# Narrower pairwise-product matmuls, and earlier, separately counted loads of the last-layer weights and biases

A Trainium2 kernel in raw Bass, reviewed for correctness before it was run.

## The reference

~~~python
import numpy as np
import jax
import jax.numpy as jnp
def _softmax(x, axis=-1):
    return jax.nn.softmax(x, axis=axis)
def _gelu(x):
    return jax.nn.gelu(x, approximate=True)
def _silu(x):
    return jax.nn.silu(x)
def _sigmoid(x):
    return jax.nn.sigmoid(x)
def _layernorm(x, axis=-1, eps=1e-05):
    m = jnp.mean(x, axis=axis, keepdims=True)
    v = jnp.var(x, axis=axis, keepdims=True)
    return (x - m) / jnp.sqrt(v + eps)
def _scatter_add(tgt, idx, src, axis=0):
    return tgt.at[idx].add(src)
def _segment_sum(src, seg, n):
    return jax.ops.segment_sum(src, seg, n)
kernel_name = 'mk_dlrm_tower_d1_rec_r8_f8fbd5'
def setup_inputs(seed: int=0):
    np.random.seed(seed)
    _w = jnp.asarray
    def _rec_inputs():
        import jax
        import jax.numpy as jnp
        _tk = jax.random.key(seed)
        ids = jnp.stack([jax.random.randint(jax.random.fold_in(_tk, 200 + f), (512,), 0, v, jnp.int32) for f, v in enumerate([1000, 1250, 12500, 125000, 1250, 1000, 1250, 1250, 1000, 12500, 1250, 12500, 1000, 12500, 12500, 1000, 12500, 12500, 12500, 1000, 1250, 1000, 1250, 1250, 1000, 1250])], axis=1)
        tbl_0 = 0.05 * jax.random.normal(jax.random.fold_in(_tk, 500 + 0), (1000, 128), jnp.float32)
        tbl_1 = 0.05 * jax.random.normal(jax.random.fold_in(_tk, 500 + 1), (1250, 128), jnp.float32)
        tbl_2 = 0.05 * jax.random.normal(jax.random.fold_in(_tk, 500 + 2), (12500, 128), jnp.float32)
        tbl_3 = 0.05 * jax.random.normal(jax.random.fold_in(_tk, 500 + 3), (125000, 128), jnp.float32)
        tbl_4 = 0.05 * jax.random.normal(jax.random.fold_in(_tk, 500 + 4), (1250, 128), jnp.float32)
        tbl_5 = 0.05 * jax.random.normal(jax.random.fold_in(_tk, 500 + 5), (1000, 128), jnp.float32)
        tbl_6 = 0.05 * jax.random.normal(jax.random.fold_in(_tk, 500 + 6), (1250, 128), jnp.float32)
        tbl_7 = 0.05 * jax.random.normal(jax.random.fold_in(_tk, 500 + 7), (1250, 128), jnp.float32)
        tbl_8 = 0.05 * jax.random.normal(jax.random.fold_in(_tk, 500 + 8), (1000, 128), jnp.float32)
        tbl_9 = 0.05 * jax.random.normal(jax.random.fold_in(_tk, 500 + 9), (12500, 128), jnp.float32)
        tbl_10 = 0.05 * jax.random.normal(jax.random.fold_in(_tk, 500 + 10), (1250, 128), jnp.float32)
        tbl_11 = 0.05 * jax.random.normal(jax.random.fold_in(_tk, 500 + 11), (12500, 128), jnp.float32)
        tbl_12 = 0.05 * jax.random.normal(jax.random.fold_in(_tk, 500 + 12), (1000, 128), jnp.float32)
        tbl_13 = 0.05 * jax.random.normal(jax.random.fold_in(_tk, 500 + 13), (12500, 128), jnp.float32)
        tbl_14 = 0.05 * jax.random.normal(jax.random.fold_in(_tk, 500 + 14), (12500, 128), jnp.float32)
        tbl_15 = 0.05 * jax.random.normal(jax.random.fold_in(_tk, 500 + 15), (1000, 128), jnp.float32)
        tbl_16 = 0.05 * jax.random.normal(jax.random.fold_in(_tk, 500 + 16), (12500, 128), jnp.float32)
        tbl_17 = 0.05 * jax.random.normal(jax.random.fold_in(_tk, 500 + 17), (12500, 128), jnp.float32)
        tbl_18 = 0.05 * jax.random.normal(jax.random.fold_in(_tk, 500 + 18), (12500, 128), jnp.float32)
        tbl_19 = 0.05 * jax.random.normal(jax.random.fold_in(_tk, 500 + 19), (1000, 128), jnp.float32)
        tbl_20 = 0.05 * jax.random.normal(jax.random.fold_in(_tk, 500 + 20), (1250, 128), jnp.float32)
        tbl_21 = 0.05 * jax.random.normal(jax.random.fold_in(_tk, 500 + 21), (1000, 128), jnp.float32)
        tbl_22 = 0.05 * jax.random.normal(jax.random.fold_in(_tk, 500 + 22), (1250, 128), jnp.float32)
        tbl_23 = 0.05 * jax.random.normal(jax.random.fold_in(_tk, 500 + 23), (1250, 128), jnp.float32)
        tbl_24 = 0.05 * jax.random.normal(jax.random.fold_in(_tk, 500 + 24), (1000, 128), jnp.float32)
        tbl_25 = 0.05 * jax.random.normal(jax.random.fold_in(_tk, 500 + 25), (1250, 128), jnp.float32)
        _rk = jax.random.fold_in(_tk, 7)
        r_dense_x = -0.000514642 + 1.00011 * jax.random.normal(jax.random.fold_in(_rk, 101), (512, 128), jnp.float32)
        W_top1 = 0.0456912 * jax.random.normal(jax.random.fold_in(_tk, 801), (479, 512), jnp.float32)
        W_top2 = 0.0441942 * jax.random.normal(jax.random.fold_in(_tk, 802), (512, 256), jnp.float32)
        W_top3 = 0.0625 * jax.random.normal(jax.random.fold_in(_tk, 803), (256, 1), jnp.float32)
        b_top1 = jnp.zeros((512,), jnp.float32)
        b_top2 = jnp.zeros((256,), jnp.float32)
        return (r_dense_x, ids, tbl_0, tbl_1, tbl_2, tbl_3, tbl_4, tbl_5, tbl_6, tbl_7, tbl_8, tbl_9, tbl_10, tbl_11, tbl_12, tbl_13, tbl_14, tbl_15, tbl_16, tbl_17, tbl_18, tbl_19, tbl_20, tbl_21, tbl_22, tbl_23, tbl_24, tbl_25, W_top1, b_top1, W_top2, b_top2, W_top3)
    r_dense_x, ids, tbl_0, tbl_1, tbl_2, tbl_3, tbl_4, tbl_5, tbl_6, tbl_7, tbl_8, tbl_9, tbl_10, tbl_11, tbl_12, tbl_13, tbl_14, tbl_15, tbl_16, tbl_17, tbl_18, tbl_19, tbl_20, tbl_21, tbl_22, tbl_23, tbl_24, tbl_25, W_top1, b_top1, W_top2, b_top2, W_top3 = _rec_inputs()
    def _L0_rec_setup():
        import jax, jax.numpy as jnp
        import numpy as np
        F = 26
        D = 128
        B = 2048
        _TRIU_I, _TRIU_J = np.triu_indices(F + 1, k=1)
        _TRIU_I = jnp.asarray(_TRIU_I)
        _TRIU_J = jnp.asarray(_TRIU_J)
        key = jax.random.key(seed)
        k1, k2 = jax.random.split(key)
        sparse_x = jax.random.normal(k1, (B, F, D), dtype=jnp.float32)
        dense_x = jax.random.normal(k2, (B, D), dtype=jnp.float32)
        return {'sparse_x': sparse_x, 'dense_x': dense_x}
    _L0_rec_all = _L0_rec_setup()
    _L0_rec_in = {k: v for k, v in _L0_rec_all.items() if k in ()}
    del _L0_rec_all
    return {'r_dense_x': r_dense_x, 'ids': ids, 'tbl_0': tbl_0, 'tbl_1': tbl_1, 'tbl_2': tbl_2, 'tbl_3': tbl_3, 'tbl_4': tbl_4, 'tbl_5': tbl_5, 'tbl_6': tbl_6, 'tbl_7': tbl_7, 'tbl_8': tbl_8, 'tbl_9': tbl_9, 'tbl_10': tbl_10, 'tbl_11': tbl_11, 'tbl_12': tbl_12, 'tbl_13': tbl_13, 'tbl_14': tbl_14, 'tbl_15': tbl_15, 'tbl_16': tbl_16, 'tbl_17': tbl_17, 'tbl_18': tbl_18, 'tbl_19': tbl_19, 'tbl_20': tbl_20, 'tbl_21': tbl_21, 'tbl_22': tbl_22, 'tbl_23': tbl_23, 'tbl_24': tbl_24, 'tbl_25': tbl_25, 'W_top1': W_top1, 'b_top1': b_top1, 'W_top2': W_top2, 'b_top2': b_top2, 'W_top3': W_top3}
def reference(r_dense_x, ids, tbl_0, tbl_1, tbl_2, tbl_3, tbl_4, tbl_5, tbl_6, tbl_7, tbl_8, tbl_9, tbl_10, tbl_11, tbl_12, tbl_13, tbl_14, tbl_15, tbl_16, tbl_17, tbl_18, tbl_19, tbl_20, tbl_21, tbl_22, tbl_23, tbl_24, tbl_25, W_top1, b_top1, W_top2, b_top2, W_top3):
    import jax
    import jax.numpy as jnp
    def _L0_rec_ref(sparse_x, dense_x):
        import jax, jax.numpy as jnp
        import numpy as np
        F = 26
        D = 128
        B = 2048
        _TRIU_I, _TRIU_J = np.triu_indices(F + 1, k=1)
        _TRIU_I = jnp.asarray(_TRIU_I)
        _TRIU_J = jnp.asarray(_TRIU_J)
        combined = jnp.concatenate([sparse_x, dense_x[:, None, :]], axis=1)
        interact = jnp.einsum('bfd,bgd->bfg', combined, combined)
        return interact[:, _TRIU_I, _TRIU_J]
    e = jnp.stack([tbl_0[ids[:, 0]], tbl_1[ids[:, 1]], tbl_2[ids[:, 2]], tbl_3[ids[:, 3]], tbl_4[ids[:, 4]], tbl_5[ids[:, 5]], tbl_6[ids[:, 6]], tbl_7[ids[:, 7]], tbl_8[ids[:, 8]], tbl_9[ids[:, 9]], tbl_10[ids[:, 10]], tbl_11[ids[:, 11]], tbl_12[ids[:, 12]], tbl_13[ids[:, 13]], tbl_14[ids[:, 14]], tbl_15[ids[:, 15]], tbl_16[ids[:, 16]], tbl_17[ids[:, 17]], tbl_18[ids[:, 18]], tbl_19[ids[:, 19]], tbl_20[ids[:, 20]], tbl_21[ids[:, 21]], tbl_22[ids[:, 22]], tbl_23[ids[:, 23]], tbl_24[ids[:, 24]], tbl_25[ids[:, 25]]], axis=1)
    z = _L0_rec_ref(e, r_dense_x)
    z = z.reshape(z.shape[0], -1)
    h = jnp.concatenate([z, r_dense_x], axis=1)
    h = jnp.maximum(h @ W_top1 + b_top1, 0.0)
    h = jnp.maximum(h @ W_top2 + b_top2, 0.0)
    y = h @ W_top3
    return y
_drawn_inputs = setup_inputs
def setup_inputs(seed=0):
    import zlib
    import numpy as np
    out = dict(_drawn_inputs(seed))
    spreads = {'b_top1': (0.0, 0.1), 'b_top2': (0.0, 0.1)}
    factors = {}
    for name, (base, spread) in spreads.items():
        noise = np.random.default_rng([zlib.crc32(name.encode()), seed]).standard_normal(out[name].shape)
        drawn = base * np.exp(spread * noise) if base else spread * noise
        out[name] = jnp.asarray(drawn.astype(out[name].dtype))
    for name, factor in factors.items():
        out[name] = (out[name] * factor).astype(out[name].dtype)
    return out
~~~

## The kernel before

This version passed the check below.

~~~python
from contextlib import ExitStack
import concourse.bass as bass
from concourse import mybir
F32 = mybir.dt.float32
F32R = mybir.dt.float32r
I32 = mybir.dt.int32
ALU = mybir.AluOpType
ACT = mybir.ActivationFunctionType
P = 128
B, D = 512, 128
FIELDS = 26
VECS = FIELDS + 1
QUAD = 32
TILES = B // P
PICKED = [0, 5, 8, 12, 15, 19, 21]
SMALL = 1000
ROWS_EACH = 8
SP_ROWS = SMALL // ROWS_EACH
PARTS = 2
GATHERED = [f for f in range(FIELDS) if f not in PICKED]
K = len(PICKED)
ORDER = [FIELDS] + PICKED + GATHERED
AHEAD = K + 1
BLOCKS = [list(range(k, min(k + 4, VECS))) for k in range(AHEAD, VECS, 4)]
NB = len(BLOCKS)
FIRST = ([("lookup", k) for k in range(3)] + [("block", 0), ("lookup", 3), ("block", 1), ("block", 2), ("lookup", 4), ("block", 3)]
         + [("lookup", k) for k in range(5, K - 1)] + [("block", k) for k in range(4, NB)] + [("lookup", K - 1)])
GROUP = P // QUAD
GROUPS = P // GROUP
STEPS = (VECS + GROUP - 1) // GROUP
COLS = STEPS * GROUP
SPARE = QUAD - VECS
XROWS = GROUP * SPARE * STEPS
FILL = 8
FILLS = GROUPS // FILL
BY_DVE = ROWS_EACH - 1
WARM = 10
TP = 3
N1, N2 = 512, 256
C1, C2 = N1 // P, N2 // P
def build(nc, x_t, ids, picked_ids, picked_tables, tables, w1, b1, w2, b2, w3, out):
    ids_v = ids.rearrange("(p t) f -> p t f", t=TILES)
    with ExitStack() as ctx:
        def sb(name, shape, dt=F32):
            return ctx.enter_context(nc.sbuf_tensor(name, shape, dt))
        def pb(name, shape):
            return ctx.enter_context(nc.psum_tensor(name, shape, F32))
        def sem(name):
            return ctx.enter_context(nc.semaphore(name))
        row_no = sb("row_no", [P, ROWS_EACH])
        last_row = sb("last_row", [P, 1])
        off = sb("off", [P, 2, B])
        ids_all = sb("ids_all", [P, K, B], I32)
        tbl = sb("tbl", [P, K, ROWS_EACH, D])
        hot = sb("hot", [P, 2, ROWS_EACH, B], F32R)
        part = sb("part", [P, 2, PARTS, ROWS_EACH, D], F32R)
        found = sb("found", [D, AHEAD, B])
        ident = sb("ident", [P, P])
        idx = sb("idx", [P, 2, FIELDS], I32)
        rows = sb("rows", [P, VECS - AHEAD, D])
        xt = sb("xt", [D, P, QUAD])
        zt = sb("zt", [P, STEPS, P])
        w1_sb = sb("w1_sb", [P, STEPS, N1])
        w2_sb = sb("w2_sb", [P, C1, N2])
        w3_sb = sb("w3_sb", [P, C2])
        b1_sb = sb("b1_sb", [P, C1])
        b2_sb = sb("b2_sb", [P, C2])
        h1 = sb("h1", [P, C1, P])
        h2 = sb("h2", [P, C2, P])
        y_sb = sb("y_sb", [P, TILES])
        tp = pb("tp", [P, TP, 4, P])
        gram = pb("gram", [P, 2, FILL, P])
        ps2 = pb("ps2", [P, 4, P])
        def lookup_bank(k):
            return gram[:, (k + K) % 2, 0:4, :].rearrange("d a b -> d (a b)")
        def chunk(c):
            return gram[:, c // 2, 4 * (c % 2), :]
        s_pool = sem("pool_cleared")
        s_zero = sem("ident_zeroed")
        s_ident = sem("ident_ready")
        s_no = sem("row_no_ready")
        s_pad = sem("pads_zeroed")
        s_ids = [sem(f"picked_ids_in_{k}") for k in range(K)]
        s_tbl = [sem(f"picked_table_in_{k}") for k in range(K)]
        s_hot = sem("one_hot_ready")
        s_off = sem("distance_ready")
        s_last = sem("last_one_hot_ready")
        s_hi = sem("high_part_ready")
        s_lo = sem("low_part_ready")
        s_look = sem("looked_up")
        s_found = sem("found_copied")
        s_idx = [sem(f"idx_in_{i}") for i in range(2)]
        s_dense = sem("dense_in")
        s_spare = sem("spare_rows_in")
        s_rows = [sem(f"rows_in_{k}") for k in range(NB)]
        s_w1 = sem("w1_in")
        s_w2 = sem("w2_in")
        s_tr = [sem(f"transposed_{k}") for k in range(NB)]
        s_warm = sem("warmed_up")
        s_xt = sem("xt_blocks_ready")
        s_xp = sem("xt_picked_ready")
        s_gram = sem("gram_ready")
        s_za = sem("z_copied_act")
        s_zv = sem("z_copied_dve")
        s_l1 = sem("layer1_ready")
        s_h1 = sem("h1_ready")
        s_l2 = sem("layer2_ready")
        s_h2 = sem("h2_ready")
        s_l3 = sem("layer3_ready")
        s_y = sem("y_ready")
        s_out = sem("out_written")
        block = ctx.enter_context(nc.Block())
        gathers = [16 * len(blk) for blk in BLOCKS]
        def xt_block(eng, copy, t, k):
            blk = BLOCKS[k]
            eng.wait_ge(s_tr[k], t + 2)
            copy(xt[:, :, blk[0]:blk[-1] + 1], tp[:, k % TP, 0:len(blk), :].rearrange("d f b -> d b f")
                 ).then_inc(s_xt, 1)
        def z_copies(copy, f, samples, done):
            b0 = GROUP * FILL * f
            for s in samples:
                for q in range(GROUP):
                    last = copy(
                        zt[QUAD * q:QUAD * q + VECS, :, b0 + s:b0 + GROUP * FILL:GROUP].rearrange("p j g -> p g j"),
                        gram[QUAD * s:QUAD * s + VECS, f % 2, :, s * COLS + q:(s + 1) * COLS:GROUP])
            last.then_inc(done, 1)
        def picked_id_loads(eng, k):
            eng.dma_start(ids_all[:, k, :],
                          picked_ids[k:k + 1, :].to_broadcast([P, B])).then_inc(s_ids[k], 16)
        def picked_table_loads(eng, k):
            eng.dma_start(tbl[0:SP_ROWS, k],
                          picked_tables[k].rearrange("(p c) d -> p c d", c=ROWS_EACH)).then_inc(s_tbl[k], 16)
        def spare_rows(eng, t):
            n = SPARE * STEPS
            for q in range(GROUP):
                eng.dma_start(zt[QUAD * q + VECS:QUAD * (q + 1), :, :],
                              x_t[n * q:n * (q + 1), t, :].rearrange("(i j) b -> i j b", j=STEPS)
                              ).then_inc(s_spare, 16)
        @block.sync
        def _(sp):
            def row_ids(t):
                sp.dma_start(idx[:, t % 2, :], ids_v[:, t, :]).then_inc(s_idx[t % 2], 16)
            row_ids(0)
            picked_table_loads(sp, 0)
            for k in range(1, K):
                picked_id_loads(sp, k)
                picked_table_loads(sp, k)
            row_ids(1)
            sp.dma_start(found[:, 0, :], x_t[0:D].rearrange("d t b -> d (t b)")).then_inc(s_dense, 16)
            for t in range(1, TILES):
                if t + 1 < TILES:
                    for k in range(NB):
                        sp.wait_ge(s_rows[k], gathers[k] * t)
                    row_ids(t + 1)
                if t == 1:
                    spare_rows(sp, 0)
                    for j in range(STEPS):
                        sp.dma_start(w1_sb[:, j, :], w1[:, j, :]).then_inc(s_w1, 16)
                    sp.dma_start(w2_sb[:, :, :], w2.rearrange("(c p) n -> p c n", p=P)).then_inc(s_w2, 16)
                    sp.dma_start(w3_sb[:, :], w3).then_inc(s_w2, 16)
                    sp.dma_start(b1_sb[:, :], b1).then_inc(s_w2, 16)
                    sp.dma_start(b2_sb[:, :], b2).then_inc(s_w2, 16)
                sp.wait_ge(s_l1, C1 * t)
                spare_rows(sp, t)
            sp.wait_ge(s_y, TILES + 1)
            sp.dma_start(out.rearrange("(p t) o -> p (t o)", t=TILES), y_sb[:, :]).then_inc(s_out, 16)
            sp.wait_ge(s_out, 16)
        @block.gpsimd
        def _(pool):
            pool.iota(row_no[:, :], [[1, ROWS_EACH]], base=0, channel_multiplier=ROWS_EACH,
                      allow_small_or_imprecise_dtypes=True).then_inc(s_no, 1)
            pool.iota(last_row[:, :], [[1, 1]], base=1 - ROWS_EACH, channel_multiplier=-ROWS_EACH,
                      allow_small_or_imprecise_dtypes=True).then_inc(s_no, 1)
            pool.memset(ident[:, :], 0.0).then_inc(s_zero, 1)
            pool.wait_ge(s_zero, 1)
            pool.affine_select(out=ident[:, :], in_=ident[:, :], compare_op=ALU.not_equal, fill=1.0,
                               base=0, pattern=[[-1, P]], channel_multiplier=1).then_inc(s_ident, 1)
            with pool.Fori(0, TILES // 2) as pair:
                for i in range(2):
                    t = 2 * pair + i
                    pool.wait_ge(s_idx[i], 16 * pair + 16)
                    for k, blk in enumerate(BLOCKS):
                        pool.wait_ge(s_tr[k], t + 1)
                        pool.sem_inc(s_pool, 1)
                        for p in blk:
                            f = ORDER[p]
                            pool.indirect_dma_start(
                                rows[:, p - AHEAD, :], None, tables[f][:, :],
                                bass.IndirectOffsetOnAxis(ap=idx[:, i, f:f + 1], axis=0),
                            ).then_inc(s_rows[k], 16)
        @block.scalar
        def _(act):
            def copy(dst, src):
                return act.activation(dst, src, ACT.Copy)
            def high_part(k):
                act.wait_ge(s_tbl[k], 16)
                if k >= 2:
                    act.wait_ge(s_look, k - 1)
                copy(part[0:SP_ROWS, k % 2, 0], tbl[0:SP_ROWS, k]).then_inc(s_hi, 1)
            def last_one_hot(k):
                act.wait_ge(s_ids[k], 16)
                act.activation(off[0:SP_ROWS, k % 2, :], ids_all[0:SP_ROWS, k, :], ACT.Square,
                               bias=last_row[0:SP_ROWS, :]).then_inc(s_off, 1)
                act.wait_ge(s_off, k + 1)
                if k >= 2:
                    act.wait_ge(s_look, k - 1)
                act.activation(hot[0:SP_ROWS, k % 2, BY_DVE, :], off[0:SP_ROWS, k % 2, :], ACT.Relu,
                               bias=1.0, scale=-1.0).then_inc(s_last, 1)
            picked_id_loads(act, 0)
            act.wait_ge(s_no, 2)
            act.sem_inc(s_h1, 1)
            act.sem_inc(s_y, 1)
            for k in range(2):
                last_one_hot(k)
                high_part(k)
            for what, k in FIRST:
                if what == "block":
                    xt_block(act, copy, 0, k)
                    continue
                act.wait_ge(s_look, k + 1)
                if k == K - 1:
                    copy(xt[:, :, K], lookup_bank(k)[:, 0:P]).then_inc(s_xp, 1)
                copy(found[:, k + 1, :], lookup_bank(k)).then_inc(s_found, 1)
                if k == K - 2:
                    act.wait_ge(s_found, K - 1)
                    act.wait_ge(s_dense, 16)
                    copy(xt[:, :, 0:K].rearrange("d b k -> d k b"), found[:, 0:K, 0:P])
                if k + 2 < K:
                    high_part(k + 2)
                    last_one_hot(k + 2)
            act.wait_ge(s_found, K)
            act.wait_ge(s_dense, 16)
            act.wait_ge(s_w2, 64)
            def ahead(t):
                copy(xt[:, :, 0:AHEAD].rearrange("d b k -> d k b"),
                     found[:, :, bass.ds(t * P, P)]).then_inc(s_xp, 1)
            def tile(t, last):
                for f in range(FILLS):
                    act.wait_ge(s_gram, FILLS * t + (f + 1))
                    z_copies(copy, f, (0, 1), s_za)
                if not last:
                    ahead(t + 1)
                for c in range(C1):
                    act.wait_ge(s_l1, C1 * t + (c + 1))
                    act.activation(h1[:, c, :], chunk(c), ACT.Relu, bias=b1_sb[:, c:c + 1]).then_inc(s_h1, 1)
                act.wait_ge(s_l2, t + 1)
                for c in range(C2):
                    act.activation(h2[:, c, :], ps2[:, c, :], ACT.Relu, bias=b2_sb[:, c:c + 1]).then_inc(s_h2, 1)
                act.wait_ge(s_l3, t + 1)
                copy(y_sb[:, bass.ds(t, 1)], ps2[:, C2, 0:1]).then_inc(s_y, 1)
            with act.Fori(0, TILES - 1) as t:
                tile(t, False)
            tile(TILES - 1, True)
        @block.vector
        def _(dve):
            dve.memset(xt[:, :, VECS:QUAD], 0.0).then_inc(s_pad, 1)
            dve.wait_ge(s_no, 1)
            def one_hot(k):
                dve.wait_ge(s_ids[k], 16)
                if k >= 2:
                    dve.wait_ge(s_look, k - 1)
                for c in range(BY_DVE):
                    made = dve.tensor_scalar(hot[0:SP_ROWS, k % 2, c, :], ids_all[0:SP_ROWS, k, :],
                                             row_no[0:SP_ROWS, c:c + 1], None, ALU.is_equal)
                    if c in (BY_DVE // 2, BY_DVE - 1):
                        made.then_inc(s_hot, 1)
            def low_part(k):
                dve.wait_ge(s_hi, k + 1)
                dve.tensor_tensor(part[0:SP_ROWS, k % 2, 1], tbl[0:SP_ROWS, k], part[0:SP_ROWS, k % 2, 0],
                                  ALU.subtract).then_inc(s_lo, 1)
            def z_fills(t):
                for f in range(FILLS):
                    dve.wait_ge(s_gram, FILLS * t + (f + 1))
                    z_copies(dve.tensor_copy, f, (2, 3), s_zv)
            def tile(t):
                dve.wait_ge(s_gram, FILLS * t)
                for k in range(NB):
                    xt_block(dve, dve.tensor_copy, t, k)
                dve.wait_ge(s_l1, C1 * t)
                z_fills(t)
            for k in range(K):
                one_hot(k)
                low_part(k)
            z_fills(0)
            with dve.Fori(1, TILES) as t:
                tile(t)
        @block.tensor
        def _(pe):
            for k in range(NB):
                pe.sem_inc(s_tr[k], 1)
            def lookup(k):
                i = k % 2
                if k >= 2:
                    pe.wait_ge(s_found, k - 1)
                for n, ready in enumerate((s_hi, s_lo)):
                    pe.wait_ge(ready, k + 1)
                    for c in range(ROWS_EACH):
                        if n == 0 and c in (0, BY_DVE // 2 + 1):
                            pe.wait_ge(s_hot, 2 * k + (1 if c == 0 else 2))
                        if n == 0 and c == BY_DVE:
                            pe.wait_ge(s_last, k + 1)
                        last = pe.matmul(lookup_bank(k), part[0:SP_ROWS, i, n, c, :], hot[0:SP_ROWS, i, c, :],
                                         start=n == 0 and c == 0, stop=n == PARTS - 1 and c == ROWS_EACH - 1)
                last.then_inc(s_look, 1)
            def transposes(t, k, follows):
                pe.wait_ge(s_rows[k], gathers[k] * t + gathers[k])
                if k >= TP:
                    pe.wait_ge(s_xt, NB * t + (k - TP + 1))
                elif follows:
                    pe.wait_ge(s_xt, NB * t)
                for i, p in enumerate(BLOCKS[k]):
                    last = pe.transpose(tp[:, k % TP, i, :], rows[:, p - AHEAD, :], ident[:, :])
                last.then_inc(s_tr[k], 1)
            def products(t, f):
                if f >= 2:
                    for done in (s_za, s_zv):
                        pe.wait_ge(done, FILLS * t + (f - 1))
                else:
                    pe.wait_ge(s_h1, C1 * t + 1)
                for g in range(FILL):
                    b0 = (f * FILL + g) * GROUP
                    last = pe.matmul(
                        gram[:, f % 2, g, 0:GROUP * COLS].rearrange("p (s v) -> p s v", s=GROUP),
                        xt[:, b0:b0 + GROUP, :].rearrange("d s v -> d (s v)"),
                        xt[:, b0:b0 + GROUP, 0:COLS], start=True, stop=True)
                last.then_inc(s_gram, 1)
            def layer1(c):
                for j in range(STEPS):
                    last = pe.matmul(chunk(c), w1_sb[:, j, c * P:(c + 1) * P], zt[:, j, :],
                                     start=j == 0, stop=j == STEPS - 1)
                last.then_inc(s_l1, 1)
            def layer2(t, j):
                pe.wait_ge(s_h1, C1 * t + (j + 2))
                for c in range(C2):
                    last = pe.matmul(ps2[:, c, :], w2_sb[:, j, c * P:(c + 1) * P], h1[:, j, :],
                                     start=j == 0 and c == 0, stop=j == C1 - 1, skip_group_check=True)
                if j == C1 - 1:
                    last.then_inc(s_l2, 1)
            def layer3(t):
                pe.wait_ge(s_h2, C2 * t + C2)
                for c in range(C2):
                    last = pe.matmul(ps2[:, C2, 0:1], h2[:, c, :], w3_sb[:, c:c + 1],
                                     start=c == 0, stop=c == C2 - 1)
                last.then_inc(s_l3, 1)
            def open_products(t):
                pe.wait_ge(s_xt, NB * t + NB)
                pe.wait_ge(s_xp, t + 1)
                products(t, 0)
            def layers(t, following):
                steps = iter(following)
                for _ in range(TP):
                    next(steps, None)
                pe.wait_ge(s_spare, 16 * GROUP * t + 16 * GROUP)
                for done in (s_za, s_zv):
                    pe.wait_ge(done, FILLS * t + FILLS)
                layer1(0)
                layer1(1)
                pe.wait_ge(s_y, t + 1)
                for j in range(2, C1):
                    layer2(t, j - 2)
                    layer1(j)
                    next(steps, None)
                layer2(t, C1 - 2)
                layer2(t, C1 - 1)
                for _ in steps:
                    pass
            pe.wait_ge(s_ident, 1)
            for n in range(WARM):
                last = pe.matmul(ps2[:, n % 4, :], ident[:, :], ident[:, :], start=True, stop=True)
            last.then_inc(s_warm, 1)
            for what, k in FIRST:
                if what == "lookup":
                    lookup(k)
                else:
                    transposes(0, k, False)
            pe.wait_ge(s_pad, 1)
            pe.wait_ge(s_warm, 1)
            pe.wait_ge(s_found, K - 1)
            open_products(0)
            pe.wait_ge(s_found, K)
            products(0, 1)
            pe.wait_ge(s_w1, 16 * STEPS)
            pe.wait_ge(s_w2, 64)
            with pe.Fori(0, TILES - 1) as t:
                for f in range(2, FILLS):
                    products(t, f)
                layers(t, (transposes(t + 1, k, True) for k in range(NB)))
                open_products(t + 1)
                layer3(t)
                products(t + 1, 1)
            for f in range(2, FILLS):
                products(TILES - 1, f)
            layers(TILES - 1, ())
            layer3(TILES - 1)
def pair_rows():
    row = {}
    for i in range(VECS):
        for j in range(i + 1, VECS):
            row[i, j] = len(row)
    pairs = len(row)
    nothing = pairs + D
    out = [[nothing] * STEPS for _ in range(P)]
    for q in range(GROUP):
        for r in range(QUAD):
            for j in range(STEPS):
                b = GROUP * j + q
                if r >= VECS:
                    out[QUAD * q + r][j] = pairs + min((q * SPARE + r - VECS) * STEPS + j, D)
                elif r < b < VECS:
                    out[QUAD * q + r][j] = row[min(ORDER[r], ORDER[b]), max(ORDER[r], ORDER[b])]
    return out
def kernel(**inputs):
    import numpy as np
    import concourse.bacc as bacc
    from concourse.bass_utils import run_bass_kernel_spmd as run
    nc = bacc.Bacc("TRN2", target_bir_lowering=False, num_devices=1)
    arrays = {}
    def give(name, a):
        arrays[name] = np.ascontiguousarray(a)
        return nc.dram_tensor(name, a.shape, mybir.dt.from_np(arrays[name].dtype), kind="ExternalInput").ap()
    w1 = np.asarray(inputs["W_top1"])
    padded = np.concatenate([w1, np.zeros((1, N1), w1.dtype)])
    ids, x = np.asarray(inputs["ids"]), np.asarray(inputs["r_dense_x"])
    args = [
        give("x_t", np.concatenate([x, np.zeros((B, XROWS - D), x.dtype)], 1).reshape(P, TILES, XROWS).transpose(2, 1, 0)),
        give("ids", ids),
        give("picked_ids", ids.reshape(P, TILES, FIELDS)[:, :, PICKED].transpose(2, 1, 0).reshape(K, B)),
        give("picked_tables", np.stack([np.asarray(inputs[f"tbl_{f}"]) for f in PICKED])),
        {f: give(f"tbl_{f}", inputs[f"tbl_{f}"]) for f in GATHERED},
        give("w1", padded[np.array(pair_rows())]),
        give("b1", np.asarray(inputs["b_top1"]).reshape(C1, P).T),
        give("w2", inputs["W_top2"]),
        give("b2", np.asarray(inputs["b_top2"]).reshape(C2, P).T),
        give("w3", np.asarray(inputs["W_top3"]).reshape(C2, P).T),
    ]
    out = nc.dram_tensor("y", (B, 1), F32, kind="ExternalOutput").ap()
    build(nc, *args, out)
    return run(nc, [arrays], core_ids=[0]).results[0]["y"]
~~~

## The change

The pairwise-product matmuls fill only the first 123 Gram partitions, up to the last one that is later read, so the last sample's five padding columns are dropped from the stationary operand and from the PSUM output. The small loads of `w3`, `b1` and `b2` move ahead of the SP engine's first wait and get their own semaphore, `s_small`. ScalarE then needs only the biases before its first tile and no longer waits for the large `w2` load. TensorE still waits for `w1`, `w2` and the small operands before the layers.

~~~diff
--- before.py
+++ after.py
@@ -27,8 +27,9 @@
          + [("lookup", k) for k in range(5, K - 1)] + [("block", k) for k in range(4, NB)] + [("lookup", K - 1)])
 GROUP = P // QUAD
 GROUPS = P // GROUP
 STEPS = (VECS + GROUP - 1) // GROUP
+FIRSTS = P - QUAD + VECS
 COLS = STEPS * GROUP
 SPARE = QUAD - VECS
 XROWS = GROUP * SPARE * STEPS
 FILL = 8
@@ -94,8 +95,9 @@
         s_spare = sem("spare_rows_in")
         s_rows = [sem(f"rows_in_{k}") for k in range(NB)]
         s_w1 = sem("w1_in")
         s_w2 = sem("w2_in")
+        s_small = sem("w3_and_biases_in")
         s_tr = [sem(f"transposed_{k}") for k in range(NB)]
         s_warm = sem("warmed_up")
         s_xt = sem("xt_blocks_ready")
         s_xp = sem("xt_picked_ready")
@@ -146,8 +148,10 @@
                 picked_id_loads(sp, k)
                 picked_table_loads(sp, k)
             row_ids(1)
             sp.dma_start(found[:, 0, :], x_t[0:D].rearrange("d t b -> d (t b)")).then_inc(s_dense, 16)
+            for to, small in ((w3_sb, w3), (b1_sb, b1), (b2_sb, b2)):
+                sp.dma_start(to[:, :], small).then_inc(s_small, 16)
             for t in range(1, TILES):
                 if t + 1 < TILES:
                     for k in range(NB):
                         sp.wait_ge(s_rows[k], gathers[k] * t)
@@ -156,11 +160,8 @@
                     spare_rows(sp, 0)
                     for j in range(STEPS):
                         sp.dma_start(w1_sb[:, j, :], w1[:, j, :]).then_inc(s_w1, 16)
                     sp.dma_start(w2_sb[:, :, :], w2.rearrange("(c p) n -> p c n", p=P)).then_inc(s_w2, 16)
-                    sp.dma_start(w3_sb[:, :], w3).then_inc(s_w2, 16)
-                    sp.dma_start(b1_sb[:, :], b1).then_inc(s_w2, 16)
-                    sp.dma_start(b2_sb[:, :], b2).then_inc(s_w2, 16)
                 sp.wait_ge(s_l1, C1 * t)
                 spare_rows(sp, t)
             sp.wait_ge(s_y, TILES + 1)
             sp.dma_start(out.rearrange("(p t) o -> p (t o)", t=TILES), y_sb[:, :]).then_inc(s_out, 16)
@@ -229,9 +230,9 @@
                     high_part(k + 2)
                     last_one_hot(k + 2)
             act.wait_ge(s_found, K)
             act.wait_ge(s_dense, 16)
-            act.wait_ge(s_w2, 64)
+            act.wait_ge(s_small, 48)
             def ahead(t):
                 copy(xt[:, :, 0:AHEAD].rearrange("d b k -> d k b"),
                      found[:, :, bass.ds(t * P, P)]).then_inc(s_xp, 1)
             def tile(t, last):
@@ -319,10 +320,10 @@
                     pe.wait_ge(s_h1, C1 * t + 1)
                 for g in range(FILL):
                     b0 = (f * FILL + g) * GROUP
                     last = pe.matmul(
-                        gram[:, f % 2, g, 0:GROUP * COLS].rearrange("p (s v) -> p s v", s=GROUP),
-                        xt[:, b0:b0 + GROUP, :].rearrange("d s v -> d (s v)"),
+                        gram[0:FIRSTS, f % 2, g, 0:GROUP * COLS].rearrange("p (s v) -> p s v", s=GROUP),
+                        xt[:, b0:b0 + GROUP, :].rearrange("d s v -> d (s v)")[:, 0:FIRSTS],
                         xt[:, b0:b0 + GROUP, 0:COLS], start=True, stop=True)
                 last.then_inc(s_gram, 1)
             def layer1(c):
                 for j in range(STEPS):
@@ -379,9 +380,10 @@
             open_products(0)
             pe.wait_ge(s_found, K)
             products(0, 1)
             pe.wait_ge(s_w1, 16 * STEPS)
-            pe.wait_ge(s_w2, 64)
+            pe.wait_ge(s_w2, 16)
+            pe.wait_ge(s_small, 48)
             with pe.Fori(0, TILES - 1) as t:
                 for f in range(2, FILLS):
                     products(t, f)
                 layers(t, (transposes(t + 1, k, True) for k in range(NB)))
~~~

## The check

The check is the build for the chip, then a run in the instruction-level simulator with its race detector on. The run must end, and the outputs must be finite and agree with the reference within bounds. The ways it can end:

A. it passes
B. a data race: two accesses to the same memory (SBUF, PSUM or DRAM) that nothing orders, a PSUM bank conflict among them
C. a semaphore race: a wait that different increments can meet, or an increment or clear that is not ordered with a wait and can change what the wait sees
D. deadlock or hang: instructions wait on each other for ever, whether the build finds the cycle, the simulator stops, or the run times out
E. NaN or inf turns up in an output or on the way
F. wrong values: finite, but they differ from the reference by more than the check allows
G. a read of memory that was never written or still holds another tile's data, or an access out of bounds
H. the build refuses the kernel: no space, an operand or instruction that the hardware rules do not allow, or a check of the builder such as low-precision accumulation
I. the chip stops the program with an error

## The review, before the run

**Gram output rows.** `FIRSTS = P - QUAD + VECS` is 128 - 32 + 27 = 123. The only readers of the products are the `z_copies`, at `gram[QUAD * s:QUAD * s + VECS, ...]` with s up to 3. The highest slice is 96:123, so its last row is 122 and every row read is written. Columns are unchanged: `GROUP * COLS` is 112, and s=3 reads columns 84 to 111.

**Gram rows 123 to 127.** Products no longer write them. `gram[:, f % 2]` spans 4 KiB per partition, so `gram` is four banks and `chunk(c)` begins bank c. `layer1` writes all 128 partitions of columns 0:128 with `start=j == 0`, which overwrites whatever was there. The later j accumulate on that result. ScalarE reads `chunk(c)` only after `s_l1`. In banks 1 and 3 those rows may still be unwritten before the first `layer1`, but nothing reads them by then.

**Written-bits.** The Trainium skill's PSUM page says a start matmul clears its bank over each 32-partition quadrant it touches. M=123 still touches four quadrants, as 128 did. Each product is its own start/stop group and no other group is open in that bank. The `lookup` groups in banks 0 and 2 are closed and copied out first (`s_found` at K - 1, then K).

**Stationary operand.** `xt[:, b0:b0 + GROUP, :]` merges to 128 contiguous elements, and `[:, 0:FIRSTS]` keeps 123 of them. `lookup_bank(k)[:, 0:P]` already slices a rearranged view, so the form builds. `xt` is plain F32 and the output starts at partition 0. An odd column count breaks no rule in view. The moving operand still reads padding column 27, so the padding memset must still be ordered before the products, and the `s_pad` wait is still there.

**`s_small`.** Three DMAs of 16 give exactly 48. ScalarE waits 48 before the first use of `b1_sb` or `b2_sb`; PE waits 48 before `w3_sb`. Both waits precede the Fori loops and need the complete total, so no partial set of completions can satisfy them. The three destinations are written once.

**`s_w2`.** Only the `w2_sb` load increments it now, by 16, and PE waits 16. No wait for 64 is left.

**Ordering lost on ScalarE.** This deserves the least trust. The old wait for 64 also placed ScalarE after SP's `s_rows` waits, since `w2` was issued behind them. Its tile work after that point needs:
- `zt` writes on partitions 32q to 32q+26. `spare_rows` writes 32q+27 to 32q+31, which is disjoint, and PE waits for `s_spare` separately.
- `gram` reads, ordered by `s_gram`.
- `ahead(1)` into `xt`, after all four `s_gram` waits of tile 0. Its source needs `s_found` and `s_dense`, both still waited on.
- `h1`, `h2` and `y_sb`, ordered by `s_l1`, `s_l2` and `s_l3`.

None of these used the gather ordering. `rows` is read only by PE behind `s_rows`, and `idx` reuse is still guarded on SP.

**ScalarE beside VectorE at tile 0.** They may now copy the same Gram bank together. Samples 0 and 1 lie in quadrants 0 and 1; samples 2 and 3 lie in quadrants 2 and 3. Their `zt` columns differ modulo 4. Tiles 1 to 3 already ran this way in the version that passed.

**Deadlock.** The moved DMAs are issued before SP's first wait, and ScalarE has one fewer upstream dependency. Every wait in the loops is unchanged, including `s_spare` and `s_l1`. No new cycle can form.

**Resources and numerics.** One semaphore is added, about 56 in total. No buffer grows. The products that are used have the same operands and the same contraction.

Chances: A 0.94, B 0.015, C 0.01, D 0.005, E 0.005, F 0.005, G 0.005, H 0.01, I 0.005.

Forecast: A

## The result

The version passed the check.

## An earlier try

An earlier version of this change failed with a data race:

~~~text
PsumBankConflict: PSUM bank conflict (core 0): Activation READ(ps2) and the earlier PE WRITE(ps2) both use PSUM bank 7, partitions 0-31, and nothing orders them: the earlier instruction is PE instruction #228 and engine Activation is only synchronized with PE instructions through #227. Two engines may not access one 2048-byte PSUM bank within the same 32-partition quadrant at the same time, reads included and whether or not their bytes overlap (here partitions 0-127 on PE and 0-127 on Activation): the bank is one single-ported RAM per partition and the hardware does not arbitrate. On trn2 the NEFF runs to completion and NRT reports TRAINIUM_NC_ERROR_TYPE_PSUM_COLLISION (NRT_EXEC_COMPLETED_WITH_ERR, code 1004), a colliding read can return corrupted data and a colliding Activation or DVE write is mostly dropped; measured for every pairing of a PE write, an Activation read or write and a DVE read or write in one block, clean across quadrants and across banks. Order the two with a semaphore wait, or put them on different banks. (neuron-cc's scheduler fences such pairs, in a pass concourse does not run; Tile serializes the accesses to each PSUM bank.)
[cut]
~~~

From that version to this one:

~~~diff
--- before.py
+++ after.py
@@ -107,7 +107,7 @@
         s_l1 = sem("layer1_ready")
         s_h1 = sem("h1_ready")
         s_l2 = sem("layer2_ready")
-        s_h2 = [sem("h2_by_act_ready"), sem("h2_by_dve_ready")]
+        s_h2 = sem("h2_ready")
         s_l3 = sem("layer3_ready")
         s_y = sem("y_ready")
         s_out = sem("out_written")
@@ -244,8 +244,9 @@
                 for c in range(C1):
                     act.wait_ge(s_l1, C1 * t + (c + 1))
                     act.activation(h1[:, c, :], chunk(c), ACT.Relu, bias=b1_sb[:, c:c + 1]).then_inc(s_h1, 1)
-                act.wait_ge(s_l2, C2 * t + 1)
-                act.activation(h2[:, 0, :], ps2[:, 0, :], ACT.Relu, bias=b2_sb[:, 0:1]).then_inc(s_h2[0], 1)
+                act.wait_ge(s_l2, t + 1)
+                for c in range(C2):
+                    act.activation(h2[:, c, :], ps2[:, c, :], ACT.Relu, bias=b2_sb[:, c:c + 1]).then_inc(s_h2, 1)
                 act.wait_ge(s_l3, t + 1)
                 copy(y_sb[:, bass.ds(t, 1)], ps2[:, C2, 0:1]).then_inc(s_y, 1)
             with act.Fori(0, TILES - 1) as t:
@@ -272,25 +273,18 @@
                 for f in range(FILLS):
                     dve.wait_ge(s_gram, FILLS * t + (f + 1))
                     z_copies(dve.tensor_copy, f, (2, 3), s_zv)
-            def second_h2(t):
-                dve.wait_ge(s_l2, C2 * t + C2)
-                dve.tensor_scalar(h2[:, 1, :], ps2[:, 1, :], b2_sb[:, 1:2], 0.0, ALU.add, ALU.max
-                                  ).then_inc(s_h2[1], 1)
             def tile(t):
                 dve.wait_ge(s_gram, FILLS * t)
                 for k in range(NB):
                     xt_block(dve, dve.tensor_copy, t, k)
-                second_h2(t - 1)
                 dve.wait_ge(s_l1, C1 * t)
                 z_fills(t)
             for k in range(K):
                 one_hot(k)
                 low_part(k)
             z_fills(0)
-            dve.wait_ge(s_small, 48)
             with dve.Fori(1, TILES) as t:
                 tile(t)
-            second_h2(TILES - 1)
         @block.tensor
         def _(pe):
             for k in range(NB):
@@ -341,11 +335,10 @@
                 for c in range(C2):
                     last = pe.matmul(ps2[:, c, :], w2_sb[:, j, c * P:(c + 1) * P], h1[:, j, :],
                                      start=j == 0 and c == 0, stop=j == C1 - 1, skip_group_check=True)
-                    if j == C1 - 1:
-                        last.then_inc(s_l2, 1)
+                if j == C1 - 1:
+                    last.then_inc(s_l2, 1)
             def layer3(t):
-                pe.wait_ge(s_h2[0], t + 1)
-                pe.wait_ge(s_h2[1], t + 1)
+                pe.wait_ge(s_h2, C2 * t + C2)
                 for c in range(C2):
                     last = pe.matmul(ps2[:, C2, 0:1], h2[:, c, :], w3_sb[:, c:c + 1],
                                      start=c == 0, stop=c == C2 - 1)
~~~

## Which parts matter

Each of these was run through the same check:

- the change without its part at lines 150 to 150 (from `for t in range(1, TILES):`) of the kernel before: deadlocked ("DeadlockException: Deadlock detected! / simulate(): machine quiescent with 17 timeline(s) still parked — deadlock: /   core 0 I-134: parked on SemWait { wait: SyncWait { sync_type: semaphore, id: 138, ant_name: Some("transposed_0"), wait_mode: sem_ge_reg, wait_value: None, wait_reg: Some("Pool_tmp_131") }, receive_overhead_ns: 8 }")
- the change without its part at lines 160 to 162 (from `sp.dma_start(w3_sb[:, :], w3).then_inc(s_w2, 16)`) of the kernel before: failed with a data race ("RaceCondition: Single-core race (core 0) / WRITE(w3_sb) without proper synchronization with prior op WRITE(w3_sb) that updates w3_and_biases_in to 16, but this WRITE only waited on w3_and_biases_in >= 0. Both are SDMA packets (numbered per (queue, engine) ring, over the whole run, in the order their producers registered them): prior is packets on HWDGE queue of SP (qSPDynamicHW) engines 0,1,2,3,4,5,6,7,8,9,10,11,12,13,14,15 (#16 on engine 0); current is packets on HWDGE queue of SP (qSPDynamicHW) engines 0,1,2,3,4,5,6,7,8,9,10,11,12,13,14,15 (#32 on engi")
- the change without its part at lines 323 to 383 (from `gram[:, f % 2, g, 0:GROUP * COLS].rearrange("p (s v) -> p s v", s=GROU`) of the kernel before: deadlocked ("DeadlockException: Deadlock detected! / simulate(): machine quiescent with 25 timeline(s) still parked — deadlock: /   core 0 I-137: parked on SemWait { wait: SyncWait { sync_type: semaphore, id: 138, ant_name: Some("transposed_0"), wait_mode: sem_ge_reg, wait_value: None, wait_reg: Some("Pool_tmp_134") }, receive_overhead_ns: 8 }")

## Why

**The small loads.** SP issues three loads with `.then_inc(s_small, 16)` before its first wait, so the total is 48. ScalarE and TensorE each wait for 48 before their `Fori` loops, so neither can pass on a partial total.

The run without line 150's part fixes the producer's role. The old loads are also gone there, so nothing ever increments `s_small`:
- ScalarE stops at `act.wait_ge(s_small, 48)`, and TensorE at `pe.wait_ge(s_small, 48)`, just before its `Fori`.
- The printed line names a Pool wait on `transposed_0` instead. Pool's `pool.wait_ge(s_tr[k], t + 1)` asks 3 for block 0 at t = 2. The initial `sem_inc` and `transposes(0, 0)` give 2, and the third increment lies inside the loop that TensorE never enters. Pool is a later victim.

**One load per buffer.** The run that keeps lines 160 to 162 loads `w3_sb` twice from the SP queue, and the detector reports a write against a write. Sharing a queue did not order the two; the Trainium skill's DMA page says the same. That version would also let four loads raise `s_w2` towards 64 while TensorE waits for 16. The run stopped at the race, so it does not settle that hazard.

**The reduced count.** `s_w2` now has one producer of 16. The run without lines 323 to 383 keeps `pe.wait_ge(s_w2, 64)`:
- TensorE stops there, before its loop.
- ScalarE passes `s_small` and does the first two fills of tile 0, then asks `s_gram` for 3. That increment comes from `products(0, 2)`, inside TensorE's loop.
- Pool again shows up as parked on `transposed_0`.

That run restores the 128-row products as well, so it says nothing about the narrowing by itself.

**The narrowed products.** The highest row read is 96 + 26 = 122, and 123 rows are written. A bound of 122 would leave that row unwritten in the half of each `gram` slot that no lookup fills, and `z_copies` would read it (not run). Once the lookups have been copied out, rows 123 to 127 are read only in `chunk(c)`, after `layer1` has overwritten them there with `start=j == 0`.

**Bank 7.** `tp` takes 6 KiB per partition, `gram` 8 KiB and `ps2` 2 KiB, so all of `ps2` is one bank. The earlier try incremented `s_l2` after each `c`. ScalarE then read `ps2[:, 0, :]` while TensorE could still write `ps2[:, 1, :]`. The columns are disjoint but the bank and quadrants are shared, and the tool reported instruction #228 as unordered with a reader synchronized through #227.

Here one increment follows the last matmul, and ScalarE waits for `t + 1`. The later accesses are also closed:
- `layer3` writes the bank only after `pe.wait_ge(s_h2, C2 * t + C2)`, when both reads are done.
- The next `layer2` follows `pe.wait_ge(s_y, t + 1)`, when the previous tile's result has been copied from `ps2` into `y_sb`.

**Not settled.** No run leaves out only the narrowing, or only ScalarE's new wait. By count, an `act.wait_ge(s_w2, 64)` left in place could never be met (not run). No timing is shown, so any gain is unmeasured.

## On a chip

The pass is a simulator's. For the five unnamed rows of a 123-column product, the Trainium skill's PSUM page gives the trn2 rule that their written-bits are set and their data stays untouched, but it lists no case of this width; for those rows the code relies only on `layer1` starting with a clearing matmul. Any speed gain is also open; nothing shown measures it.

## The review in hindsight

The forecast was right. Two steps decided it. The first counted `s_small` (three times 16 against waits of 48) and `s_w2` (16 against 16); the runs with parts left out confirm that the producer is needed and that the stale `s_w2` count of 64 had to go. The second listed what ScalarE needs once its wait for `w2` is gone and found other semaphores or disjoint partitions for each item.

There is one real gap. The review worked out bank sharing for `gram`, quadrant by quadrant, but covered `ps2` only with the line "`h1`, `h2` and `y_sb`, ordered by `s_l1`, `s_l2` and `s_l3`". It never said that `ps2` is a single bank written by TensorE and read by ScalarE. What orders ScalarE's `h2` reads behind the writes is that `s_l2` fires once per tile, after the last matmul of both column groups. The shape `[P, 4, P]` in F32 shows the single bank. The earlier try failed exactly there, so that hand-off deserved its own paragraph, although this change leaves its lines alone.

## What to carry to other kernels

When a load moves to another semaphore, recount every wait on both the old and the new one, and remove the old load: a forgotten producer or a stale count deadlocked here, and a duplicate load raced. A parked wait printed by the tool may be a later victim, so follow it to the engine that should raise its semaphore and to the wait where that engine is stuck, and so on, until you reach a wait whose count no increment in the code can supply, or a cycle. Before a semaphore is split into finer steps on a PSUM tile, check whether the pieces share a bank and quadrant, because disjoint columns do not make a read safe against a write.
